# A change to a kernel

A Trainium2 kernel in raw Bass. Each change is traced through the code before it is run; then its result is given, and at the end why.

## The inputs

From the reference program:

~~~python
kernel_name = 'mk_lm_tower_d1_tok_ids1024_r4_4e2a29'
~~~

The reference program's inputs, by name, type and shape:

~~~text
x: int32 [4, 512]
L0_tok_weight: float32 [256, 50257]
L0_tok_bias: float32 [256]
L0_attn_x_r: float32 [1, 1, 256]
L0_attn_x_w: float32 [1, 1, 256]
L0_attn_x_k: float32 [1, 1, 256]
L0_attn_x_v: float32 [1, 1, 256]
L0_attn_x_a: float32 [1, 1, 256]
L0_attn_x_g: float32 [1, 1, 256]
L0_attn_w0: float32 [1, 1, 256]
L0_attn_w1: float32 [256, 64]
L0_attn_w2: float32 [64, 256]
L0_attn_a0: float32 [1, 1, 256]
L0_attn_a1: float32 [256, 64]
L0_attn_a2: float32 [64, 256]
L0_attn_v0: float32 [1, 1, 256]
L0_attn_v1: float32 [256, 32]
L0_attn_v2: float32 [32, 256]
L0_attn_g1: float32 [256, 128]
L0_attn_g2: float32 [128, 256]
L0_attn_k_k: float32 [1, 1, 256]
L0_attn_k_a: float32 [1, 1, 256]
L0_attn_r_k: float32 [4, 64]
L0_attn_Wr: float32 [256, 256]
L0_attn_Wk: float32 [256, 256]
L0_attn_Wv: float32 [256, 256]
L0_attn_Wo: float32 [256, 256]
L0_attn_ln_w: float32 [256]
L0_attn_ln_b: float32 [256]
L0_ffn_w_red: float32 [256, 16]
L0_ffn_wg: float32 [8, 16]
L0_ffn_W1: float32 [8, 256, 512]
L0_ffn_b1: float32 [8, 512]
L0_ffn_W2: float32 [8, 512, 256]
L0_ffn_b2: float32 [8, 256]
~~~

## The kernel

This version passes the check below. Parts that the changes do not touch are left out, as marked.

~~~python
import functools
from contextlib import ExitStack
import concourse.bass as bass
from concourse import mybir
F32 = mybir.dt.float32
U32 = mybir.dt.uint32
ALU = mybir.AluOpType
ACT = mybir.ActivationFunctionType
AX = mybir.AxisListType
B, T, C = 4, 512, 256
H, HS = 4, 64
L = 32
TILES = T // L
CH = 2
SLABS = TILES // CH
BLK = CH * B
NT = BLK * L
UN = CH * H
GR = 2 * H
SL = CH * L
E, HID, G = 8, 512, 16
# ... lines 22 to 24 left out
WB, XB = 4, 8
ROUTE = """scan_t more start tiles end base passed start2 place place2 place3 place_int slot_int slot base_no of_tile owner owner2 esum score spare""".split()
SORTED = TILES + E - 1
# ... lines 28 to 38 stand in the diff
          ("before", 128), ("tile_rows", TILES), ("tile_no", SORTED), ("slots", 128), ("row_no", TILES), ("spare_no", SORTED), ("mixes", 2 * len(MIXES)), ("headed", 2 * len(HEADED)), ("r_k_of", H),
          ("ln_rows", 2 * C)]
def routed(step):
    return ROUTE.index(step) + 1
# ... lines 43 to 52 stand in the diff
        def sem(name):
            return ctx.enter_context(nc.semaphore(name))
        at = [0]
        WORDS = 52000
        arena = ctx.enter_context(nc.sbuf_tensor("arena", [128, WORDS], F32))
        def carve(*dims):
            n = 1
            for d in dims:
                n *= d
            flat = arena[:, at[0]:at[0] + n]
            at[0] += n
            assert at[0] <= WORDS, at[0]
            if len(dims) == 1:
                return flat
            names = "abcdef"[:len(dims)]
            return flat.rearrange(f"p ({' '.join(names)}) -> p {' '.join(names)}",
                                  **{k: d for k, d in zip(names[:-1], dims[:-1])})
        res = xn2 = carve(TILES, C)
        cst = {}
# ... lines 72 to 79 left out
        stats = carve(CH, 6)
        stats2 = carve(TILES, 6)
        moments, moments2 = carve(CH, 2), carve(TILES, 2)
        stdev, rstd = carve(CH), carve(CH)
        stdev2, rstd2, less_mean2 = carve(TILES), carve(TILES), carve(TILES)
# ... lines 85 to 87 left out
        ident = cst["ident"]
        shared = at[0]
        bias_rows = carve(C)
        w_sb = {k: carve(2, C) for k in "rkvo"}
        w1_sb, a1_sb, v1_sb, g1_sb = carve(2, 64), carve(2, 64), carve(2, 32), carve(2, 128)
        w2_sb, a2_sb, v2_sb, g2_sb = carve(C), carve(C), carve(C), carve(C)
        xn = carve(CH, C)
        xT = carve(2, CH + 1, B * L)
        xx = carve(2, NT).rearrange("p a (b t) -> p a b t", b=BLK)
# ... lines 97 to 99 left out
        invp, kP, bP = (carve(GR * SL) for _ in range(3))
        prod = [carve(2, B, SL + 1) for _ in range(2)]
        ar = [carve(2, CH, B, 2 * L) for _ in range(2)]
        state = carve(B, 2, HS)
        v, v2nd, vgate, sig_w, gate, rtv = (carve(CH, C) for _ in range(6))
        vsum, rt = carve(UN), carve(UN)
        vc, gw, qg = ([carve(CH, C) for _ in range(2)] for _ in range(3))
        n_b, m_k = ([carve(UN, 2 * L) for _ in range(2)] for _ in range(2))
        k_tok, b_tok = ([carve(UN, HS) for _ in range(2)] for _ in range(2))
        tu = [carve(2, UN, L) for _ in range(2)]
        y_t = carve(UN, L)
        w_s, sa = carve(C), carve(C)
        ysq, yn, z = carve(CH, C), carve(CH, C), carve(CH, C)
# ... lines 113 to 119 stand in the diff
        wg_sb, wgn, wgsq, wgT, wgs = carve(G), carve(G), carve(G), carve(E), carve(3)
        logits, ex, onehot = carve(TILES, E), carve(TILES, E), carve(TILES, E)
        ones_sb, keep_e = carve(128), carve(E * TILES)
        top, topf = carve(TILES, E), carve(TILES)
# ... lines 124 to 140 left out
        o_b, o_s = ([carve(C) for _ in range(2)] for _ in range(2))
        ps = ctx.enter_context(nc.psum_tensor("ps", [128, 8, 512], F32))
        names = """wg_sum wg_inv fold_ps fold_ok route_ps top_ok route consts_in bias_in wk_in wr_in weights_in ids_in rows_in0 rows_in1 rows_in zeroed m_half w_half s_half biased res_ok stats1_ok
        mom1_ok sd1_ok rstd1_ok lessm_ok xn_ok xT_ps xT_carry xT_ok xx_ok mix_ok k_ps kk_ok sq_ok r_ps v_ps v_ok lv_ps lv_ok
        vd_ok lwa_ps la_ok vga_ps a_ok t1_ok vg_ok vs_ok v2_ok wup_ps sig_ok lg_ps g_ps g_ok cum_ps invp_ok nrm_ps nmax_ok
# ... lines 146 to 152 stand in the diff
        s = {n: sem(n) for n in names}
        block = ctx.enter_context(nc.Block())
        def after(engine, name, n, most=None):
            if n > 0:
                engine.wait_ge(s[name], n if most is None else min(n, most))
        def quarter(b):
            return slice(L * b, L * b + L)
        def half(e):
            return slice(HS * e, HS * e + HS)
# ... lines 162 to 167 left out
        def flat(x):
            return x.rearrange("p a b -> p (a b)")
        def per_unit(x):
            return x.rearrange("p c (h i) -> p (c h) i", h=H)
        @block.sync
# ... lines 173 to 178 stand in the diff
            for dst, src in ((v1_sb, v1), (w1_sb, w1), (a1_sb, a1), (g1_sb, g1)):
                sp.dma_start(dst, src[:, :, :]).then_inc(s["weights_in"], 16)
            for dst, src, rows in ((w2_sb, w2, 65), (a2_sb, a2, 128), (v2_sb, v2, 33), (g2_sb, g2, 128)):
                sp.dma_start(dst[0:rows, :], src[:, :]).then_inc(s["weights_in"], 16)
# ... lines 183 to 190 stand in the diff
                sp.dma_start(of[:, :, 1, :], res[:, i * CH:(i + 1) * CH, :]).then_inc(s["res_kept"], 16)
                sp.wait_ge(s["xn2_ok"], i + 1)
                sp.dma_start(of[:, :, 0, :], xn2[:, i * CH:(i + 1) * CH, :]).then_inc(s["xn2_kept"], 16)
            keep(0)
            for e in range(E):
                sp.dma_start(W2_sb[:, e * HC * C:(e + 1) * HC * C], W2[e]).then_inc(s["w2_in"], 16)
            sp.dma_start(b2_sb, b2[:, :]).then_inc(s["b2_in"], 16)
            for i in range(1, SLABS):
                keep(i)
            def load_w(q):
                if q >= WB:
                    sp.wait_ge(s["pre_ok"], q - WB + 1)
                e = sp.value_load(owner[0:1, q:q + 1], min_val=0, max_val=E - 1)
                sp.dma_start(W1_s[q % WB], W1[bass.ds(e, 1)].rearrange("e p x -> (e p) x")).then_inc(s[f"w1_in{q % WB}"], 16)
            sp.wait_ge(s["owner_u"], 1)
# ... lines 206 to 208 left out
        def _(pool):
# ... lines 210 to 218 left out
            def emit(step, i):
                n, par = i + 1, i % 2
                if step == "F.stats":
                    pool.wait_ge(s["biased"], n)
                    rows = res[:, i * CH:(i + 1) * CH, :]
                    P.tensor_tensor(rows, rows, bias_rows.unsqueeze(1).broadcast_to([128, CH, C]), ALU.add).then_inc(s["res_ok"], 1)
# ... lines 225 to 227 left out
                elif step == "P.vga":
                    pool.wait_ge(s["vg_ok"], n)
                    pool.wait_ge(s["vd_ok"], n)
                    P.tensor_tensor(v2nd, v2nd, vgate, ALU.mult).then_inc(s["vs_ok"], 1)
                    pool.wait_ge(s["vs_ok"], n)
                    P.tensor_tensor(v2nd, v2nd, v, ALU.add).then_inc(s["v2_ok"], 1)
                elif step == "P.g":
                    P.tensor_tensor(gw[par], gate, ln_w.unsqueeze(1).broadcast_to([128, CH, C]), ALU.mult)
                elif step == "P.vc":
                    pool.wait_ge(s["vmean_ok"], n)
                    P.tensor_tensor(per_unit(vc[par]), per_unit(v2nd), vmean.unsqueeze(2).broadcast_to([128, UN, HS]), ALU.subtract).then_inc(s["vc_ok"], 1)
                elif step == "P.q":
                    pool.wait_ge(s["rt_ok"], n)
                    P.tensor_tensor(per_unit(rtv), per_unit(v2nd), rt.unsqueeze(2).broadcast_to([128, UN, HS]), ALU.mult).then_inc(s["rtv_ok"], 1)
                    pool.wait_ge(s["rtv_ok"], n)
# ... lines 243 to 250 stand in the diff
                    P.tensor_tensor(z, yn, qg[par], ALU.add).then_inc(s["z_ok"], 1)
            for step, i in turns():
                emit(step, i)
# ... lines 254 to 258 left out
            pool.wait_ge(s["xn2_kept"], 16 * SLABS)
# ... lines 260 to 272 left out
        def _(act):
# ... lines 274 to 277 left out
            def emit(step, i):
                n, par = i + 1, i % 2
                if step == "F.rstd":
# ... lines 281 to 286 stand in the diff
                    for c in range(CH):
                        last = A.activation(xn[:, c, :], xn[:, c, :], ACT.Identity, scale=rstd[:, c:c + 1], bias=less_mean[:, c:c + 1])
                    last.then_inc(s["xn_ok"], 1)
                elif step == "F.xT":
                    after(act, "mix_ok", 6 * i)
                    A.copy(xT[:, :, 0, :], xT[:, :, CH, :]).then_inc(s["xT_carry"], 1)
                    act.wait_ge(s["xT_carry"], n)
                    act.wait_ge(s["xT_ps"], n)
                    A.copy(xT[:, :, 1:CH + 1, :], ps[:, 0, :].rearrange("p (a c t) -> p a c t", a=2, c=CH)).then_inc(s["xT_ok"], 1)
# ... lines 296 to 304 left out
                elif step == "P.r":
                    act.wait_ge(s["r_ps"], n)
                    A.copy(r, ps[:, 2, :])
                elif step == "P.v":
                    A.preload_act_table_set("sigmoid_and_others")
                    act.wait_ge(s["v_ps"], n)
                    A.copy(flat(v), ps[:, 3, :]).then_inc(s["v_ok"], 1)
# ... lines 312 to 317 stand in the diff
                    A.copy(low_a[64:128, :], ps[64:128, 1, 0:NT]).then_inc(s["la_ok"], 1)
                elif step == "P.vga":
                    act.wait_ge(s["vga_ps"], n)
# ... lines 321 to 327 left out
                    A.activation(flat(vgate), ps[:, 2, :], ACT.Sigmoid).then_inc(s["vg_ok"], 1)
                elif step == "P.wup":
                    act.wait_ge(s["wup_ps"], n)
                    A.activation(flat(sig_w), ps[:, 3, :], ACT.Sigmoid).then_inc(s["sig_ok"], 1)
# ... lines 332 to 335 left out
                elif step == "P.g":
                    act.wait_ge(s["g_ps"], n)
                    A.copy(flat(gate), ps[:, 0, :]).then_inc(s["g_ok"], 1)
                elif step == "P.decay":
# ... lines 340 to 344 left out
                    A.activation(invp, ps[:, 2, :], ACT.Exp, scale=-DECAY).then_inc(s["invp_ok"], 1)
                elif step == "P.norm":
# ... lines 347 to 349 left out
                    A.activation(inv, inv, ACT.Ln, scale=float(2 ** LIFT), bias=lifted_least).then_inc(s["lnk_ok"], 1)
                    act.wait_ge(s["lnk_ok"], n)
                    A.activation(inv, inv, ACT.Exp, scale=-0.5, bias=lift)
                elif step == "P.rt":
                    act.wait_ge(s["rt_ps"], n)
                    after(act, "rtv_ok", i)
                    A.copy(rt, ps[:, 1, 0:UN]).then_inc(s["rt_ok"], 1)
                elif step == "P.tokk":
                    act.wait_ge(s["tokk_ps"], n)
                    A.copy(flat(k_tok[par]), ps[:, 0, :]).then_inc(s["tokk_ok"], 1)
                elif step == "P.tokb":
                    act.wait_ge(s["tokb_ps"], n)
                    A.copy(flat(b_tok[par]), ps[:, 1, :]).then_inc(s["tokb_ok"], 1)
                elif step == "Q.W0":
                    act.wait_ge(s["w_ps"], 2 * i + 1)
                    A.copy(w_s, ps[:, 4, 0:C]).then_inc(s["w_ok"], 1)
                elif step == "Q.A0":
                    act.wait_ge(s["sa_ps"], 2 * i + 1)
                    A.copy(sa, ps[:, 4, C:2 * C]).then_inc(s["sa_ok"], 1)
                elif step == "Q.W1":
                    act.wait_ge(s["w_ps"], 2 * i + 2)
                    A.copy(w_s, ps[:, 4, 0:C]).then_inc(s["w_ok"], 1)
                elif step == "Q.A1":
                    act.wait_ge(s["sa_ps"], 2 * i + 2)
                    A.copy(sa, ps[:, 4, C:2 * C]).then_inc(s["sa_ok"], 1)
                elif step == "O.sq":
                    act.wait_ge(s["y_ps"], 2 * i + 2)
                    A.activation(flat(ysq), ps[:, 5, :], ACT.Square).then_inc(s["ysq_ok"], 1)
                elif step == "O.red":
                    act.wait_ge(s["yvar_ok"], n)
                    A.activation(yrs, yvar, ACT.Ln, scale=1.0 / HS, bias=eps_gn).then_inc(s["lny_ok"], 1)
                    act.wait_ge(s["lny_ok"], n)
                    A.activation(yrs, yrs, ACT.Exp, scale=-0.5).then_inc(s["yrs_ok"], 1)
                elif step == "N.rs":
                    rows = slice(i * CH, (i + 1) * CH)
                    act.wait_ge(s["mom2_ok"], n)
                    A.activation(stdev2[:, rows], moments2[:, rows, 1], ACT.Ln, bias=eps_ln).then_inc(s["sd2_ok"], 1)
                    act.wait_ge(s["sd2_ok"], n)
                    A.activation(rstd2[:, rows], stdev2[:, rows], ACT.Exp, scale=-0.5).then_inc(s["rstd2_ok"], 1)
                elif step == "N.xn":
                    act.wait_ge(s["lessm2_ok"], n)
                    act.wait_ge(s["res_kept"], 16 * n)
# ... lines 392 to 419 stand in the diff
                b = q % 2
                act.wait_ge(s["xsT_ps"], q + 1)
                if q >= 2:
                    act.wait_ge(s["h_ps"], q - 1)
                nc.scalar.copy(x_sT[b], ps[:, b, 0:256].rearrange("p (a t) -> p a t", a=2)).then_inc(s["xsT_ok"], 1)
# ... lines 425 to 436 left out
        def _(dve):
# ... lines 438 to 440 left out
            V.memset(keep_e, 1.0).then_inc(s["ffn_set"], 1)
            dve.wait_ge(s["ffn_set"], 1)
            V.memset(keep_e.rearrange("p (e t) -> p e t", t=TILES)[:, :, 0:1], 0.0).then_inc(s["ffn_set"], 1)
# ... lines 444 to 468 left out
            def emit(step, i):
# ... lines 470 to 529 left out
                elif step == "P.masks":
# ... lines 531 to 538 left out
                    V.tensor_tensor(t_0, t_0, cst["eye"].unsqueeze(1).broadcast_to([128, UN, L]), ALU.add).then_inc(s["t0_ok"], 1)
                    dve.wait_ge(s["t0_ok"], 2 * i + 2)
                    V.transpose(flat(u_0), flat(t_0)).then_inc(s["u_ok"], 1)
                elif step == "Q.X0":
                    dve.wait_ge(s["x_ps"], 4 * i + 1)
                    V.tensor_tensor(y_t, ps[:, 4, 0:UN * L].rearrange("p (u t) -> p u t", u=UN),
                                    cst["low"][:, 0 * L:1 * L].unsqueeze(1).broadcast_to([128, UN, L]), ALU.mult).then_inc(s["x_ok"], 1)
                elif step == "Q.T0":
                    dve.wait_ge(s["t_ps"], 4 * i + 1)
                    V.tensor_tensor(flat(t_m), ps[:, 6, 0:UN * L], flat(t_m), ALU.add).then_inc(s["t_ok"], 1)
                    dve.wait_ge(s["t_ok"], 4 * i + 1)
                    V.transpose(flat(u_m), flat(t_m)).then_inc(s["u_ok"], 1)
                elif step == "Q.X1":
                    dve.wait_ge(s["x_ps"], 4 * i + 2)
                    V.tensor_tensor(y_t, ps[:, 4, 0:UN * L].rearrange("p (u t) -> p u t", u=UN),
                                    cst["low"][:, 1 * L:2 * L].unsqueeze(1).broadcast_to([128, UN, L]), ALU.mult).then_inc(s["x_ok"], 1)
                elif step == "Q.T1":
                    dve.wait_ge(s["t_ps"], 4 * i + 2)
                    V.tensor_tensor(flat(t_m), ps[:, 6, 0:UN * L], flat(t_m), ALU.add).then_inc(s["t_ok"], 1)
                    dve.wait_ge(s["t_ok"], 4 * i + 2)
                    V.transpose(flat(u_m), flat(t_m)).then_inc(s["u_ok"], 1)
                elif step == "Q.X2":
                    dve.wait_ge(s["x_ps"], 4 * i + 3)
                    V.tensor_tensor(y_t, ps[:, 4, 0:UN * L].rearrange("p (u t) -> p u t", u=UN),
                                    cst["low"][:, 2 * L:3 * L].unsqueeze(1).broadcast_to([128, UN, L]), ALU.mult).then_inc(s["x_ok"], 1)
                elif step == "Q.T2":
                    dve.wait_ge(s["t_ps"], 4 * i + 3)
                    V.tensor_tensor(flat(t_m), ps[:, 6, 0:UN * L], flat(t_m), ALU.add).then_inc(s["t_ok"], 1)
                    dve.wait_ge(s["t_ok"], 4 * i + 3)
                    V.transpose(flat(u_m), flat(t_m)).then_inc(s["u_ok"], 1)
                elif step == "Q.X3":
                    dve.wait_ge(s["x_ps"], 4 * i + 4)
                    V.tensor_tensor(y_t, ps[:, 4, 0:UN * L].rearrange("p (u t) -> p u t", u=UN),
                                    cst["low"][:, 3 * L:4 * L].unsqueeze(1).broadcast_to([128, UN, L]), ALU.mult).then_inc(s["x_ok"], 1)
                elif step == "Q.T3":
                    dve.wait_ge(s["t_ps"], 4 * i + 4)
                    V.tensor_tensor(flat(t_m), ps[:, 6, 0:UN * L], flat(t_m), ALU.add).then_inc(s["t_ok"], 1)
# ... lines 576 to 582 stand in the diff
                    whole = prod[par][:, :, :, SL:SL + 1].rearrange("p h b x -> p b h x").broadcast_to([128, B, 2, HS])
                    V.tensor_tensor(state, state, whole, ALU.mult).then_inc(s["s_ok1"], 1)
                elif step == "O.red":
                    dve.wait_ge(s["ysq_ok"], n)
                    V.reduce_sum(yvar, per_unit(ysq), axis=AX.X).then_inc(s["yvar_ok"], 1)
                elif step == "O.yn":
# ... lines 589 to 599 stand in the diff
                        last = V.bn_stats(stats2[:, t, :], res[:, t, :])
                    last.then_inc(s["stats2_ok"], 1)
                    dve.wait_ge(s["stats2_ok"], n)
                    for t in range(i * CH, (i + 1) * CH):
                        last = V.bn_aggr(moments2[:, t, :], stats2[:, t, :])
                    last.then_inc(s["mom2_ok"], 1)
                elif step == "N.lm":
                    rows = slice(i * CH, (i + 1) * CH)
# ... lines 608 to 645 stand in the diff
            dve.wait_ge(s["route"], routed("scan_t"))
            V.tensor_tensor(more, cst["tile_rows"].unsqueeze(1).broadcast_to([128, E, TILES]),
                            upto_t[:, :, TILES - 1:TILES].broadcast_to([128, E, TILES]), ALU.is_lt).then_inc(s["route"], 1)
            V.tensor_tensor(start_t, upto_t, ps[:, 4, 128:256].rearrange("p (e t) -> p e t", e=E), ALU.subtract).then_inc(s["route"], 1)
            dve.wait_ge(s["route"], routed("more"))
            V.reduce_sum(tiles_e, more, axis=AX.X).then_inc(s["route"], 1)
            dve.wait_ge(s["route"], routed("tiles"))
            V.tensor_tensor_scan(end_e, ones_sb[:, 0:E], tiles_e, 0.0, ALU.mult, ALU.add).then_inc(s["route"], 1)
            dve.wait_ge(s["route"], routed("end"))
            V.tensor_tensor(base_e, end_e, tiles_e, ALU.subtract).then_inc(s["route"], 1)
            V.tensor_tensor(passed, end_e.unsqueeze(1).broadcast_to([128, SORTED, E]),
                            cst["tile_no"].unsqueeze(2).broadcast_to([128, SORTED, E]), ALU.is_le).then_inc(s["route"], 1)
            dve.wait_ge(s["route"], routed("base"))
            V.scalar_tensor_tensor(out=start_t, in0=base_e.unsqueeze(2).broadcast_to([128, E, TILES]), scalar=128.0, in1=start_t,
                                   op0=ALU.mult, op1=ALU.add).then_inc(s["route"], 1)
            dve.wait_ge(s["route"], routed("start2"))
            V.tensor_tensor(place_e, ps[:, 4, 0:128].rearrange("p (t e) -> p t e", e=E), start_t.rearrange("p e t -> p t e"),
                            ALU.add).then_inc(s["route"], 1)
            dve.wait_ge(s["route"], routed("place"))
            V.tensor_tensor(place_e, place_e, onehot, ALU.mult).then_inc(s["route"], 1)
            dve.wait_ge(s["route"], routed("place2"))
            V.reduce_sum(place_f, place_e, axis=AX.X).then_inc(s["route"], 1)
# ... lines 668 to 676 left out
            V.scalar_tensor_tensor(out=of_tile, in0=cst["tile_no"].unsqueeze(1).broadcast_to([128, TILES, SORTED]), scalar=128.0,
                                   in1=first_f.unsqueeze(2).broadcast_to([128, TILES, SORTED]), op0=ALU.mult, op1=ALU.is_equal).then_inc(s["route"], 1)
            V.reduce_sum(owner_f, passed, axis=AX.X).then_inc(s["route"], 1)
# ... lines 680 to 704 left out
            def result(q):
# ... lines 706 to 712 left out
                V.scalar_tensor_tensor(out=o_s[b], in0=o_b[b], scalar=row_score[:, q:q + 1], in1=x_s[q % XB][:, 1, :], op0=ALU.mult,
                                       op1=ALU.add).then_inc(s["o2_ok"], 1)
# ... lines 715 to 722 left out
        def _(pe):
# ... lines 724 to 733 left out
            def by_token(w, src, bank):
                for c in range(CH):
                    for kt in range(2):
                        last = mul(ps[:, bank, c * C:(c + 1) * C], src[:, kt, c * 128:(c + 1) * 128], w[:, kt, :], start=kt == 0, stop=kt == 1)
                return last
# ... lines 739 to 742 left out
            def to_tokens(src, bank):
                for c in range(CH):
                    for h2 in range(2):
                        last = nc.tensor.transpose(ps[:, bank, c * C + h2 * 128:c * C + (h2 + 1) * 128], chunk(src, h2, c), ident)
                return last
            def emit(step, i):
                n, par = i + 1, i % 2
# ... lines 750 to 756 stand in the diff
                    last.then_inc(s["xT_ps"], 1)
                elif step == "P.k":
                    if i == 0:
# ... lines 760 to 762 left out
                    headed(w_sb["k"], mix[0], 1).then_inc(s["k_ps"], 1)
                elif step == "P.r":
# ... lines 765 to 767 left out
                    after(pe, "nb_ok", i)
                    headed(w_sb["r"], mix[1], 2).then_inc(s["r_ps"], 1)
                elif step == "P.v":
                    if i == 0:
# ... lines 772 to 780 stand in the diff
                elif step == "P.lwa":
                    pe.wait_ge(s["mix_ok"], 6 * i + 5)
                    pe.wait_ge(s["nmax_ok"], n)
                    for kt in range(2):
                        mul(ps[0:64, 1, 0:NT], w1_sb[:, kt, :], mix[0][:, kt, :], start=kt == 0, stop=kt == 1)
# ... lines 786 to 809 left out
                elif step == "P.norm":
                    pe.wait_ge(s["sq_ok"], n)
                    after(pe, "tokb_ok", i)
                    mul(ps[:, 1, :], cst["ones_bd"], ksq, start=True, stop=True).then_inc(s["nrm_ps"], 1)
                elif step == "P.rt":
                    pe.wait_ge(s["rk_ok"], n)
                    for c in range(CH):
                        for h2 in range(2):
                            last = mul(ps[:, 1, c * H + 2 * h2:c * H + 2 * h2 + 2], chunk(rk, h2, c), r_k_of[:, 2 * h2:2 * h2 + 2], start=True, stop=True)
# ... lines 819 to 824 stand in the diff
                    to_tokens(bP, 1).then_inc(s["tokb_ps"], 1)
                elif step == "P.M":
                    pe.wait_ge(s["bP_ok"], n)
                    for hp in range(2):
                        for part, (src, bank) in enumerate(((bP, 2), (kP, 3))):
                            if hp:
                                pe.wait_ge(s["m_half"], 2 * i + part + 1)
                            for c in range(CH):
                                for h in (hp, hp + 2):
                                    for b in range(B):
                                        u = c * H + h
                                        last = mul(ps[quarter(b), bank, u * 2 * L:(u + 1) * 2 * L], chunk(src, h // 2, c)[half(hp), quarter(b)],
                                                   ar[par][half(hp), h // 2, c, b, :], start=True, stop=True)
                            if not hp:
                                last.then_inc(s["m_half"], 1)
# ... lines 840 to 845 stand in the diff
                            last = mul(ps[q, 4, u * L:(u + 1) * L], n_b[par][q, u, 0:L], u_m[q, u, :], start=True, stop=True)
                    last.then_inc(s["x_ps"], 1)
                elif step == "Q.T0":
# ... lines 849 to 967 left out
                elif step == "Q.W1":
# ... lines 969 to 974 left out
                    pe.wait_ge(s["s_ok0"], n)
# ... lines 976 to 993 left out
                elif step == "Q.A1":
                    pe.wait_ge(s["w_ok"], 2 * i + 2)
                    for h in range(H):
                        for b in range(B):
# ... lines 998 to 1034 stand in the diff
                            last = mul(ps[q, 5, 1 * C + h * HS:1 * C + (h + 1) * HS], n_b[par][q, 1 * H + h, L:2 * L], sa[q, half(h)],
                                       start=False, stop=True)
                    last.then_inc(s["y_ps"], 1)
                elif step == "O.zT":
# ... lines 1039 to 1082 stand in the diff
            for t in range(TILES):
                if t % FT == 0:
                    pe.wait_ge(s["slot_ok"], t // FT + 1)
                last = mm(ps[:, 5, 0:2 * SORTED], at_slot[:, t, :], flat(wanted[:, t]), start=t == 0, stop=t == TILES - 1)
# ... lines 1087 to 1131 left out
    P = "L0_attn_"
# ... lines 1133 to 1187 left out
~~~

## The check

Each version is built for the chip and then run in the instruction-level simulator with its race detector on. The run must end, and the outputs must be finite and agree with the reference within bounds. A version can fail by a data race, a semaphore race, a deadlock, NaN or inf, wrong values, a read of memory that it has not written, or a refusal by the build. The simulator fills memory that was never written with NaN and refuses most reads of bytes that still belong to an earlier tile.

## Change 1, to the kernel above

~~~diff
--- before.py
+++ after.py
@@ -28,11 +28,14 @@
 DECAY = -0.6065306597126334
 LIFT, LN2 = 20, 0.6931471805599453
 LN_EPS, GN_EPS, KEY_LEAST = 1e-5, 0.00064, 1e-24
-ORDER = """Q.X0:0 F.xn:2 P.norm:1 O.red:-1 R.T0:0 Q.T0:0 P.v:1 R.L0:0 Q.X1:0 P.lv:1 R.T1:0 Q.T1:0 P.lwa:1 R.L1:0 F.xT:2 O.yn:-1 N.st:-2
-Q.X2:0 P.vga:1 R.T2:0 F.xx:2 Q.T2:0 R.L2:0 P.key:1 P.wup:1 Q.W0:0 O.zT:-1 P.lg:1 N.rs:-2 Q.X3:0 R.T3:0 P.cum:1 P.vc:1 N.lm:-2 P.decay:1 N.xn:-2
-R.T6:-1 Q.T3:0 P.rt:1 R.L3:0 Q.A0:0 P.kP:1 P.ar:1 P.tokk:1 P.bP:1 Q.S0:0 R.T4:0 P.k:2 P.M:1 F.stats:3 F.rstd:3 P.q:1 O.out:-1 R.L6:-1 R.L4:0
-Q.W1:0 P.g:1 O.add:-1 R.T5:0 Q.A1:0 P.tokb:1 P.masks:1 Q.S1:0 R.L5:0 O.sq:0 P.r:2 R.T7:-2 R.L7:-2 E.norm:0 E.turn:0 E.fold:0""".split()
-EARLY = 2
+ORDER = """E.norm:3 E.turn:3 E.fold:3 E.mean:3
+Q.X0:0 F.xn:2 P.norm:1 O.red:-1 Q.T0:0 P.v:1 R.X:1 Q.X1:0 P.lv:1 Q.T1:0 P.lwa:1 F.xT:2 O.yn:-1 N.st:-2
+Q.X2:0 P.vga:1 F.xx:2 Q.T2:0 P.key:1 P.wup:1 Q.W0:0 O.zT:-1 P.lg:1 E.out:1 N.rs:-2 Q.X3:0 P.cum:1 P.vc:1 N.lm:-2 P.decay:1 N.xn:-2
+Q.T3:0 P.rt:1 Q.A0:0 P.kP:1 P.ar:1 P.tokk:1 P.bP:1 Q.S0:0 P.k:2 P.M:1 F.stats:3 F.rstd:3 P.q:1 O.out:-1
+Q.W1:0 P.g:1 O.add:-1 Q.A1:0 P.tokb:1 P.masks:1 Q.S1:0 O.sq:0 P.r:2 """.split()
+LAST = """Q.X0:7 O.red:6 O.yn:6 Q.T0:7 N.st:5 Q.X1:7 N.rs:5 N.lm:5 Q.T1:7 O.zT:6 N.xn:5 Q.X2:7 Q.T2:7 Q.W0:7 O.out:6 O.add:6 Q.X3:7 N.st:6 Q.T3:7 N.rs:6 N.lm:6
+N.xn:6 Q.A0:7 R.M:5 Q.S0:7 Q.W1:7 R.M:6 Q.A1:7 Q.S1:7 O.sq:7 O.red:7 O.yn:7 O.zT:7 O.out:7 R.M:7 O.add:7 N.st:7 N.rs:7 N.lm:7 N.xn:7""".split()
+CHOICES = {5: (0, 0, 12), 6: (1, 12, 14), 7: (2, 14, 16)}
 MIXES = ["x_k", "x_r", "x_v", "x_w", "x_a", "x_g"]
 HEADED = ["k_k", "k_a", "a0"]
 CONSTS = [("ident", 128), ("ones_bd", 128), ("tri", B * SL), ("within", 2 * L), ("pairs", L), ("eye", L), ("low", 4 * L), ("iota", E),
@@ -43,10 +46,12 @@
 def turns():
     steps = [(step[:step.index(":")], int(step[step.index(":") + 1:])) for step in ORDER]
     least, most = min(ahead for _, ahead in steps), max(ahead for _, ahead in steps)
-    for turn in range(-most, SLABS - least):
+    for turn in range(-most, SLABS - 1):
         for step, ahead in steps:
             if 0 <= turn + ahead < SLABS:
                 yield step, turn + ahead
+    for step in LAST:
+        yield step[:step.index(":")], int(step[step.index(":") + 1:])
 def build(nc, table, tokens, tok_bias, consts, W, w1, w2, a1, a2, v1, v2, g1, g2, w_red, wg, W1, W2, b2, kept, out):
     ctx = ExitStack()
     with ctx:
@@ -113,7 +118,8 @@
         yvar, yrs = carve(UN), carve(UN)
         zT = carve(2, NT)
         attn_end = at[0]
-        xT2 = [carve(2, CH * 128) for _ in range(2)]
+        woT, wz = carve(2, 2, 128), carve(2, E)
+        from_x, std1 = carve(TILES, E), carve(TILES)
         W2_sb = carve(E * HC * C)
         b2_sb = carve(E * C)
         wred_sb, wl = carve(2 * 128), carve(2, E)
@@ -146,7 +152,7 @@
         lnk_ok key_ok rk_ok ar_ok rt_ps rt_ok kP_ok bP_ok tokk_ps tokk_ok tokb_ps tokb_ok vsum_ok vmean_ok vc_ok rtv_ok
         rtvb_ok m_ps nb_ok t0_ok u_ok x_ps x_ok t_ps t_ok w_ps w_ok sa_ps sa_ok s_ps y_ps s_ok0 s_sum s_ok1 ysq_ok yvar_ok
         lny_ok yrs_ok yn_ok yg_ok z_ok zT_ps zT_ok o_ps slab_ok zero_ok ffn_in b2_in w2_in stats2_ok mom2_ok sd2_ok rstd2_ok
-        lessm2_ok xn2_ok wgn_ok xT2_ps xT2_ok lg2_ps
+        lessm2_ok xn2_ok wgn_ok lx_ok lz_ps qg_ok
         logits_ok onehot_ok dif_ok exp_ok ffn_set trash_in res_kept xn2_kept wanted_ok slot_ok
         lists_ok owner_u w1_in0 w1_in1 w1_in2 w1_in3 xs_in0 xs_in1 xs_in2 xs_in3 xs_in4 xs_in5 xs_in6 xs_in7 xsT_ps xsT_ok h_ps pre_ok act_ok o2_ps ob_ok o2_ok
         o_out0 o_out1""".split()
@@ -173,6 +179,8 @@
         def _(sp):
             sp.dma_start(bias_rows, tok_bias[:, :]).then_inc(s["bias_in"], 16)
             sp.dma_start(all_consts, consts[:, :]).then_inc(s["consts_in"], 16)
+            sp.dma_start(wred_sb[0:G, :], w_red[:, :]).then_inc(s["ffn_in"], 16)
+            sp.dma_start(wg_sb[0:E, :], wg[:, :]).then_inc(s["ffn_in"], 16)
             sp.dma_start(w_sb["k"], W[1]).then_inc(s["wk_in"], 16)
             sp.dma_start(w_sb["r"], W[0]).then_inc(s["wr_in"], 16)
             sp.dma_start(w_sb["v"], W[2]).then_inc(s["weights_in"], 16)
@@ -183,8 +191,6 @@
             sp.dma_start(w_sb["o"], W[3]).then_inc(s["weights_in"], 16)
             sp.wait_ge(s["zero_ok"], 1)
             sp.dma_start(kept[0:1, :].rearrange("r (w x) -> r w x", w=2), zero_row[0:1, :].unsqueeze(1).broadcast_to([1, 2, C])).then_inc(s["trash_in"], 16)
-            sp.dma_start(wred_sb[0:G, :], w_red[:, :]).then_inc(s["ffn_in"], 16)
-            sp.dma_start(wg_sb[0:E, :], wg[:, :]).then_inc(s["ffn_in"], 16)
             def keep(i):
                 of = kept[1 + i * CH * 128:1 + (i + 1) * CH * 128, :].rearrange("(c p) (w x) -> p c w x", p=128, w=2)
                 sp.wait_ge(s["slab_ok"], i + 1)
@@ -243,8 +249,10 @@
                     P.tensor_tensor(rtv, rtv, ln_b.unsqueeze(1).broadcast_to([128, CH, C]), ALU.add).then_inc(s["rtvb_ok"], 1)
                     pool.wait_ge(s["rtvb_ok"], n)
                     pool.wait_ge(s["g_ok"], n)
-                    P.tensor_tensor(qg[par], rtv, gate, ALU.mult)
-                elif step == "O.yn":
+                    last = P.tensor_tensor(qg[par], rtv, gate, ALU.mult)
+                    if i == SLABS - 1:
+                        last.then_inc(s["qg_ok"], 1)
+                elif step == "O.yn" and i < SLABS - 1:
                     pool.wait_ge(s["yn_ok"], n)
                     P.tensor_tensor(yn, yn, gw[par], ALU.mult).then_inc(s["yg_ok"], 1)
                     pool.wait_ge(s["yg_ok"], n)
@@ -281,6 +289,7 @@
                     act.wait_ge(s["mom1_ok"], n)
                     A.activation(stdev[:, 0:CH], moments[:, 0:CH, 1], ACT.Ln, bias=eps_ln).then_inc(s["sd1_ok"], 1)
                     act.wait_ge(s["sd1_ok"], n)
+                    A.activation(std1[:, i * CH:(i + 1) * CH], stdev[:, 0:CH], ACT.Exp, scale=0.5)
                     A.activation(rstd[:, 0:CH], stdev[:, 0:CH], ACT.Exp, scale=-0.5).then_inc(s["rstd1_ok"], 1)
                 elif step == "F.xn":
                     act.wait_ge(s["lessm_ok"], n)
@@ -312,6 +321,9 @@
                 elif step == "P.lv":
                     act.wait_ge(s["lv_ps"], n)
                     A.copy(low_v[0:32, :], ps[0:32, 0, 0:NT]).then_inc(s["lv_ok"], 1)
+                    for c in range(CH):
+                        last = A.activation(from_x[:, i * CH + c, :], ps[:, 0, C + c * E:C + (c + 1) * E], ACT.Identity, scale=std1[:, i * CH + c:i * CH + c + 1])
+                    last.then_inc(s["lx_ok"], 1)
                 elif step == "P.lwa":
                     act.wait_ge(s["lwa_ps"], n)
                     A.activation(low_w[0:64, :], ps[0:64, 1, 0:NT], ACT.Tanh)
@@ -392,28 +404,28 @@
                     for t in range(i * CH, (i + 1) * CH):
                         last = A.activation(xn2[:, t, :], res[:, t, :], ACT.Identity, scale=rstd2[:, t:t + 1], bias=less_mean2[:, t:t + 1])
                     last.then_inc(s["xn2_ok"], 1)
-                elif step[:3] == "R.T" and i == SLABS - 1:
-                    j = int(step[3:])
-                    act.wait_ge(s["xT2_ps"], j + 1)
-                    after(act, "lg2_ps", j - 1)
-                    A.copy(flat(xT2[j % 2]), ps[:, j % 2, :]).then_inc(s["xT2_ok"], 1)
-                elif step == "E.norm" and i == EARLY:
+                elif step == "E.norm" and i == 0:
                     act.wait_ge(s["wg_sum"], 3)
                     A.activation(wgs[0:E, 1:2], wgs[0:E, 1:2], ACT.Ln).then_inc(s["wg_inv"], 1)
                     act.wait_ge(s["wg_inv"], 1)
                     A.activation(wgs[0:E, 2:3], wgs[0:E, 1:2], ACT.Exp, scale=-0.5).then_inc(s["wg_inv"], 1)
-                elif step == "E.turn" and i == EARLY:
+                elif step == "E.turn" and i == 0:
                     act.wait_ge(s["fold_ps"], 1)
-                    A.copy(wgT[0:G, :], ps[0:G, 0, 0:E]).then_inc(s["fold_ok"], 1)
-                elif step == "E.fold" and i == EARLY:
+                    A.copy(wgT[0:G, :], ps[0:G, 4, 0:E]).then_inc(s["fold_ok"], 1)
+                elif step == "E.fold" and i == 0:
                     act.wait_ge(s["fold_ps"], 2)
-                    A.copy(flat(wl), ps[:, 0, 0:2 * E]).then_inc(s["fold_ok"], 1)
+                    A.copy(flat(wl), ps[:, 4, 2 * E:4 * E]).then_inc(s["fold_ok"], 1)
+                elif step == "E.out" and i == 0:
+                    act.wait_ge(s["fold_ps"], 4)
+                    A.copy(woT.rearrange("p a b x -> p (a b x)"), ps[:, 4, :]).then_inc(s["fold_ok"], 1)
+                    act.wait_ge(s["fold_ps"], 5)
+                    A.copy(flat(wz), ps[:, 6, 0:2 * E]).then_inc(s["fold_ok"], 1)
                 elif step == "O.zT":
                     act.wait_ge(s["zT_ps"], n)
-                    A.copy(flat(zT), ps[:, 7, :]).then_inc(s["zT_ok"], 1)
+                    A.copy(flat(zT), ps[:, 3 if i == SLABS - 2 else 7, :]).then_inc(s["zT_ok"], 1)
             for step, i in turns():
                 emit(step, i)
-            act.wait_ge(s["dif_ok"], 1)
+            act.wait_ge(s["dif_ok"], 2)
             A.activation(ex, ex, ACT.Exp).then_inc(s["exp_ok"], 1)
             A.preload_act_table_set("gelu_and_others")
             def copy_x(q):
@@ -576,7 +588,7 @@
                 elif step == "Q.S0":
                     dve.wait_ge(s["s_ps"], 2 * i + 1)
                     V.tensor_tensor(state_by, ps_state, state_by, ALU.add).then_inc(s["s_ok0"], 1)
-                elif step == "Q.S1":
+                elif step == "Q.S1" and i < SLABS - 1:
                     dve.wait_ge(s["s_ps"], 2 * i + 2)
                     V.tensor_tensor(state_by, ps_state, state_by, ALU.add).then_inc(s["s_sum"], 1)
                     dve.wait_ge(s["s_sum"], n)
@@ -589,11 +601,22 @@
                     dve.wait_ge(s["yrs_ok"], n)
                     V.scalar_tensor_tensor(out=per_unit(yn), in0=ps[:, 5, :].rearrange("p (u x) -> p u x", u=UN), scalar=1.0,
                                            in1=yrs.unsqueeze(2).broadcast_to([128, UN, HS]), op0=ALU.mult, op1=ALU.mult).then_inc(s["yn_ok"], 1)
+                    if i == SLABS - 1:
+                        dve.wait_ge(s["yn_ok"], n)
+                        dve.wait_ge(s["qg_ok"], 1)
+                        V.tensor_tensor(yn, yn, gw[par], ALU.mult).then_inc(s["yg_ok"], 1)
+                        dve.wait_ge(s["yg_ok"], n)
+                        V.tensor_tensor(z, yn, qg[par], ALU.add).then_inc(s["z_ok"], 1)
+                elif step == "O.out":
+                    rows = slice(i * CH, (i + 1) * CH)
+                    dve.wait_ge(s["lx_ok"], n)
+                    dve.wait_ge(s["lz_ps"], n)
+                    V.tensor_tensor(logits[:, rows, :], ps[:, 6, C:C + CH * E].rearrange("p (t e) -> p t e", e=E), from_x[:, rows, :], ALU.add).then_inc(s["logits_ok"], 1)
                 elif step == "O.add":
                     dve.wait_ge(s["res_ok"], n)
                     dve.wait_ge(s["o_ps"], n)
                     rows = res[:, i * CH:(i + 1) * CH, :].rearrange("p t c -> p (t c)")
-                    V.tensor_tensor(rows, ps[:, 7, :], rows, ALU.add).then_inc(s["slab_ok"], 1)
+                    V.tensor_tensor(rows, ps[:, 3 if i == SLABS - 2 else 7, :], rows, ALU.add).then_inc(s["slab_ok"], 1)
                 elif step == "N.st":
                     dve.wait_ge(s["slab_ok"], n)
                     for t in range(i * CH, (i + 1) * CH):
@@ -608,38 +631,41 @@
                     dve.wait_ge(s["rstd2_ok"], n)
                     V.scalar_tensor_tensor(out=less_mean2[:, rows], in0=moments2[:, rows, 0], scalar=-1.0, in1=rstd2[:, rows], op0=ALU.mult,
                                            op1=ALU.mult).then_inc(s["lessm2_ok"], 1)
-                elif step[:3] == "R.L" and i == SLABS - 1:
-                    j = int(step[3:])
-                    ours = range(j * CH, (j + 1) * CH)
-                    rows = slice(j * CH, (j + 1) * CH)
-                    dve.wait_ge(s["lg2_ps"], j + 1)
-                    V.tensor_copy(logits[:, rows, :], ps[:, 2 + j % 2, 0:CH * E].rearrange("p (t e) -> p t e", e=E)).then_inc(s["logits_ok"], 1)
-                    dve.wait_ge(s["logits_ok"], j + 1)
-                    for t in ours:
+                elif step == "R.M":
+                    j, first, past = CHOICES[i]
+                    rows = slice(first, past)
+                    dve.wait_ge(s["logits_ok"], n)
+                    for t in range(first, past):
                         last = V.max(top[:, t, :], logits[:, t, :])
                     last.then_inc(s["top_ok"], 1)
                     dve.wait_ge(s["top_ok"], 3 * j + 1)
-                    for t in ours:
+                    for t in range(first, past):
                         last = V.max_index(topi[:, t, :], top[:, t, :], logits[:, t, :])
                     last.then_inc(s["top_ok"], 1)
                     dve.wait_ge(s["top_ok"], 3 * j + 2)
                     V.tensor_copy(topf[:, rows], topi[:, rows, 0]).then_inc(s["top_ok"], 1)
                     dve.wait_ge(s["top_ok"], 3 * j + 3)
-                    V.tensor_tensor(onehot[:, rows, :], cst["iota"].unsqueeze(1).broadcast_to([128, CH, E]),
-                                    topf[:, rows].unsqueeze(2).broadcast_to([128, CH, E]), ALU.is_equal).then_inc(s["onehot_ok"], 1)
-                elif step == "E.norm" and i == EARLY:
+                    V.tensor_tensor(onehot[:, rows, :], cst["iota"].unsqueeze(1).broadcast_to([128, past - first, E]),
+                                    topf[:, rows].unsqueeze(2).broadcast_to([128, past - first, E]), ALU.is_equal).then_inc(s["onehot_ok"], 1)
+                elif step == "E.norm" and i == 0:
                     dve.wait_ge(s["ffn_in"], 32)
                     V.tensor_tensor(wgsq[0:E, :], wg_sb[0:E, :], wg_sb[0:E, :], ALU.mult).then_inc(s["wg_sum"], 1)
                     dve.wait_ge(s["wg_sum"], 1)
                     V.reduce_sum(wgs[0:E, 0:1], wgsq[0:E, :], axis=AX.X).then_inc(s["wg_sum"], 1)
                     dve.wait_ge(s["wg_sum"], 2)
                     V.tensor_scalar(wgs[0:E, 1:2], wgs[0:E, 0:1], 1e-8, None, ALU.max).then_inc(s["wg_sum"], 1)
-                elif step == "E.turn" and i == EARLY:
+                elif step == "E.turn" and i == 0:
                     dve.wait_ge(s["wg_inv"], 2)
                     V.tensor_scalar(wgn[0:E, :], wg_sb[0:E, :], wgs[0:E, 2:3], None, ALU.mult).then_inc(s["wgn_ok"], 1)
+                elif step == "E.mean" and i == 0:
+                    dve.wait_ge(s["fold_ps"], 3)
+                    V.scalar_tensor_tensor(out=wl, in0=ps[:, 5, 0:E].unsqueeze(1).broadcast_to([128, 2, E]), scalar=-1.0 / C, in1=wl,
+                                           op0=ALU.mult, op1=ALU.add).then_inc(s["fold_ok"], 1)
             for step, i in turns():
                 emit(step, i)
             V.tensor_tensor(ex, logits, top[:, :, 0:1].broadcast_to([128, TILES, E]), ALU.subtract).then_inc(s["dif_ok"], 1)
+            dve.wait_ge(s["dif_ok"], 1)
+            V.tensor_tensor(ex, ex, rstd2.unsqueeze(2).broadcast_to([128, TILES, E]), ALU.mult).then_inc(s["dif_ok"], 1)
             dve.wait_ge(s["ffn_set"], 2)
             dve.wait_ge(s["route_ps"], 1)
             V.tensor_tensor_scan(upto_t.rearrange("p e t -> p (e t)"), keep_e, ps[:, 4, 128:256], 0.0, ALU.mult, ALU.add).then_inc(s["route"], 1)
@@ -750,7 +776,7 @@
                 t_m, u_m = tu[par][:, 0], tu[par][:, 1]
                 if step == "F.xT":
                     pe.wait_ge(s["xn_ok"], n)
-                    after(pe, "lv_ok", i)
+                    after(pe, "lx_ok", i)
                     for p in range(2):
                         for c in range(CH):
                             last = nc.tensor.transpose(ps[:, 0, p * NT + c * 128:p * NT + (c + 1) * 128], xn[:, c, p * 128:(p + 1) * 128], ident)
@@ -772,9 +798,15 @@
                         pe.wait_ge(s["weights_in"], 16 * 10)
                     pe.wait_ge(s["mix_ok"], 6 * i + 3)
                     by_token(w_sb["v"], mix[2], 3).then_inc(s["v_ps"], 1)
+                elif step == "R.X":
+                    if i == 0:
+                        pe.wait_ge(s["fold_ok"], 3)
+                    after(pe, "g_ok", i)
+                    after(pe, "lx_ok", i)
+                    for c in range(CH):
+                        for p in range(2):
+                            mul(ps[:, 0, C + c * E:C + (c + 1) * E], xT[:, p, c + 1, :], wl[:, p, :], start=p == 0, stop=p == 1)
                 elif step == "P.lv":
-                    if i == EARLY + 2:
-                        pe.wait_ge(s["fold_ok"], 2)
                     for kt in range(2):
                         last = mul(ps[0:32, 0, 0:NT], v1_sb[:, kt, :], mix[2][:, kt, :], start=kt == 0, stop=kt == 1)
                     last.then_inc(s["lv_ps"], 1)
@@ -819,6 +851,7 @@
                     last.then_inc(s["rt_ps"], 1)
                 elif step == "P.tokk":
                     pe.wait_ge(s["kP_ok"], n)
+                    pe.wait_ge(s["lx_ok"], n)
                     to_tokens(kP, 0).then_inc(s["tokk_ps"], 1)
                 elif step == "P.tokb":
                     after(pe, "kk_ok", i + 2, 1 * SLABS)
@@ -840,6 +873,8 @@
                     last.then_inc(s["m_ps"], 1)
                 elif step == "Q.X0":
                     pe.wait_ge(s["u_ok"], 4 * i + 1)
+                    if i == 0:
+                        pe.wait_ge(s["fold_ok"], 5)
                     for u in range(UN):
                         for b in range(B):
                             q = quarter(b)
@@ -998,37 +1033,40 @@
                             q = quarter(b)
                             last = mul(ps[q, 4, C + h * HS:C + (h + 1) * HS], t_m[q, 1 * H + h, :], w_s[q, half(h)], start=True, stop=True)
                     last.then_inc(s["sa_ps"], 1)
-                    after(pe, "slab_ok", i)
-                    for h in range(H):
-                        for b in (0, 1):
-                            q = quarter(b)
-                            last = mul(ps[half(h % 2), 6 + b % 2, b // 2 * 128 + h // 2 * HS:b // 2 * 128 + (h // 2 + 1) * HS], k_tok[par][q, 1 * H + h, :],
-                                       vc[par][q, 1, half(h)], start=h < 2, stop=False)
+                    if i < SLABS - 1:
+                        after(pe, "slab_ok", i)
+                        for h in range(H):
+                            for b in (0, 1):
+                                q = quarter(b)
+                                last = mul(ps[half(h % 2), 6 + b % 2, b // 2 * 128 + h // 2 * HS:b // 2 * 128 + (h // 2 + 1) * HS], k_tok[par][q, 1 * H + h, :],
+                                           vc[par][q, 1, half(h)], start=h < 2, stop=False)
                 elif step == "Q.S1":
                     pe.wait_ge(s["sa_ok"], 2 * i + 2)
-                    for h in range(H):
-                        for b in (0, 1):
-                            q = quarter(b)
-                            last = mul(ps[half(h % 2), 6 + b % 2, b // 2 * 128 + h // 2 * HS:b // 2 * 128 + (h // 2 + 1) * HS], b_tok[par][q, 1 * H + h, :],
-                                       sa[q, half(h)], start=False, stop=True)
-                    last.then_inc(s["s_half"], 1)
+                    if i < SLABS - 1:
+                        for h in range(H):
+                            for b in (0, 1):
+                                q = quarter(b)
+                                last = mul(ps[half(h % 2), 6 + b % 2, b // 2 * 128 + h // 2 * HS:b // 2 * 128 + (h // 2 + 1) * HS], b_tok[par][q, 1 * H + h, :],
+                                           sa[q, half(h)], start=False, stop=True)
+                        last.then_inc(s["s_half"], 1)
                     for h in range(H // 2):
                         for b in range(B):
                             q = quarter(b)
                             last = mul(ps[q, 5, 1 * C + h * HS:1 * C + (h + 1) * HS], n_b[par][q, 1 * H + h, L:2 * L], sa[q, half(h)],
                                        start=False, stop=True)
-                    pe.wait_ge(s["s_half"], 2 * i + 2)
-                    for h in range(H):
-                        for b in (2, 3):
-                            q = quarter(b)
-                            last = mul(ps[half(h % 2), 6 + b % 2, b // 2 * 128 + h // 2 * HS:b // 2 * 128 + (h // 2 + 1) * HS], k_tok[par][q, 1 * H + h, :],
-                                       vc[par][q, 1, half(h)], start=False, stop=False)
-                    for h in range(H):
-                        for b in (2, 3):
-                            q = quarter(b)
-                            last = mul(ps[half(h % 2), 6 + b % 2, b // 2 * 128 + h // 2 * HS:b // 2 * 128 + (h // 2 + 1) * HS], b_tok[par][q, 1 * H + h, :],
-                                       sa[q, half(h)], start=False, stop=True)
-                    last.then_inc(s["s_ps"], 1)
+                    if i < SLABS - 1:
+                        pe.wait_ge(s["s_half"], 2 * i + 2)
+                        for h in range(H):
+                            for b in (2, 3):
+                                q = quarter(b)
+                                last = mul(ps[half(h % 2), 6 + b % 2, b // 2 * 128 + h // 2 * HS:b // 2 * 128 + (h // 2 + 1) * HS], k_tok[par][q, 1 * H + h, :],
+                                           vc[par][q, 1, half(h)], start=False, stop=False)
+                        for h in range(H):
+                            for b in (2, 3):
+                                q = quarter(b)
+                                last = mul(ps[half(h % 2), 6 + b % 2, b // 2 * 128 + h // 2 * HS:b // 2 * 128 + (h // 2 + 1) * HS], b_tok[par][q, 1 * H + h, :],
+                                           sa[q, half(h)], start=False, stop=True)
+                        last.then_inc(s["s_ps"], 1)
                     for h in range(H // 2, H):
                         for b in range(B):
                             q = quarter(b)
@@ -1039,44 +1077,50 @@
                     pe.wait_ge(s["z_ok"], n)
                     for p in range(2):
                         for c in range(CH):
-                            last = nc.tensor.transpose(ps[:, 7, p * NT + c * 128:p * NT + (c + 1) * 128], z[:, c, p * 128:(p + 1) * 128], ident)
+                            last = nc.tensor.transpose(ps[:, 3 if i == SLABS - 2 else 7, p * NT + c * 128:p * NT + (c + 1) * 128], z[:, c, p * 128:(p + 1) * 128], ident)
                     last.then_inc(s["zT_ps"], 1)
-                elif step[:3] == "R.T" and i == SLABS - 1:
-                    j = int(step[3:])
-                    pe.wait_ge(s["xn2_ok"], j + 1)
-                    if j < 2:
-                        pe.wait_ge(s["g_ok" if j == 0 else "tokb_ok"], SLABS)
+                elif step == "E.turn" and i == 0:
+                    pe.wait_ge(s["wgn_ok"], 1)
+                    nc.tensor.transpose(ps[0:G, 4, 0:E], wgn[0:E, :], ident[0:E, 0:E]).then_inc(s["fold_ps"], 1)
+                elif step == "E.fold" and i == 0:
+                    pe.wait_ge(s["fold_ok"], 1)
+                    for p in range(2):
+                        last = mul(ps[:, 4, (2 + p) * E:(3 + p) * E], wred_sb[0:G, p * 128:(p + 1) * 128], wgT[0:G, :], start=True, stop=True)
+                    last.then_inc(s["fold_ps"], 1)
+                elif step == "E.mean" and i == 0:
+                    pe.wait_ge(s["fold_ok"], 2)
+                    pe.wait_ge(s["ffn_set"], 1)
+                    for p in range(2):
+                        last = mul(ps[:, 5, 0:E], ones_sb, wl[:, p, :], start=p == 0, stop=p == 1)
+                    last.then_inc(s["fold_ps"], 1)
+                elif step == "E.out" and i == 0:
+                    pe.wait_ge(s["fold_ok"], 3)
+                    pe.wait_ge(s["weights_in"], 16 * 10)
+                    for p in range(2):
+                        for kt in range(2):
+                            last = nc.tensor.transpose(ps[:, 4, (p * 2 + kt) * 128:(p * 2 + kt + 1) * 128], w_sb["o"][:, kt, p * 128:(p + 1) * 128], ident)
+                    last.then_inc(s["fold_ps"], 1)
+                    pe.wait_ge(s["fold_ok"], 4)
+                    for kt in range(2):
+                        for p in range(2):
+                            last = mul(ps[:, 6, kt * E:(kt + 1) * E], woT[:, p, kt, :], wl[:, p, :], start=p == 0, stop=p == 1)
+                    last.then_inc(s["fold_ps"], 1)
+                elif step == "O.out":
+                    if i == SLABS - 2:
+                        pe.wait_ge(s["t_ok"], 4 * SLABS - 1)
                     else:
-                        pe.wait_ge(s["xT2_ok"], j - 1)
-                    for p in range(2):
-                        for c in range(CH):
-                            last = nc.tensor.transpose(ps[:, j % 2, p * NT + c * 128:p * NT + (c + 1) * 128], xn2[:, j * CH + c, p * 128:(p + 1) * 128], ident)
-                    last.then_inc(s["xT2_ps"], 1)
-                elif step[:3] == "R.L" and i == SLABS - 1:
-                    j = int(step[3:])
-                    pe.wait_ge(s["xT2_ok"], j + 1)
-                    after(pe, "logits_ok", j - 1)
+                        after(pe, "s_ok0", i + 2, 1 * SLABS)
+                    pe.wait_ge(s["zT_ok"], n)
+                    after(pe, "logits_ok", i)
                     for c in range(CH):
                         for p in range(2):
-                            last = mul(ps[:, 2 + j % 2, c * E:(c + 1) * E], xT2[j % 2][:, p, c * 128:(c + 1) * 128], wl[:, p, :], start=p == 0, stop=p == 1)
-                    last.then_inc(s["lg2_ps"], 1)
-                elif step == "E.turn" and i == EARLY:
-                    pe.wait_ge(s["wgn_ok"], 1)
-                    pe.wait_ge(s["g_ok"], i + 2)
-                    nc.tensor.transpose(ps[0:G, 0, 0:E], wgn[0:E, :], ident[0:E, 0:E]).then_inc(s["fold_ps"], 1)
-                elif step == "E.fold" and i == EARLY:
-                    pe.wait_ge(s["fold_ok"], 1)
-                    for p in range(2):
-                        last = mul(ps[:, 0, p * E:(p + 1) * E], wred_sb[0:G, p * 128:(p + 1) * 128], wgT[0:G, :], start=True, stop=True)
-                    last.then_inc(s["fold_ps"], 1)
-                elif step == "O.out":
-                    after(pe, "s_ok0", i + 2, 1 * SLABS)
-                    pe.wait_ge(s["zT_ok"], n)
-                    by_token(w_sb["o"], zT, 7).then_inc(s["o_ps"], 1)
+                            last = mul(ps[:, 6, C + c * E:C + (c + 1) * E], zT[:, p, c * 128:(c + 1) * 128], wz[:, p, :], start=p == 0, stop=p == 1)
+                    last.then_inc(s["lz_ps"], 1)
+                    by_token(w_sb["o"], zT, 3 if i == SLABS - 2 else 7).then_inc(s["o_ps"], 1)
             for step, i in turns():
                 emit(step, i)
             mm = nc.tensor.matmul
-            pe.wait_ge(s["onehot_ok"], SLABS)
+            pe.wait_ge(s["onehot_ok"], 3)
             mm(ps[:, 4, 0:128], cst["before"], onehot.rearrange("p t e -> p (t e)"), start=True, stop=True)
             mm(ps[:, 4, 128:256], ones_sb, onehot.rearrange("p t e -> p e t"), start=True, stop=True).then_inc(s["route_ps"], 1)
             pe.wait_ge(s["wanted_ok"], 1)
~~~

### Trace

1. The diff in order.
- `ORDER` drops R.T/R.L, moves the E steps to turn -3 and adds `R.X:1`, `E.mean:3` and `E.out:1`. `LAST` and `CHOICES` are new.
- `turns()` stops at turn 6 and then plays `LAST`.
- `xT2` (512 words) goes; `woT`, `wz`, `from_x`, `std1` (512+16+128+16) arrive.
- Semaphores `lx_ok`, `lz_ps`, `qg_ok` replace three others.
- `wred_sb` and `wg_sb` load earlier.
- Pool leaves `O.yn:7` to DVE.
- ACT adds `std1`, the `from_x` copy and `E.out`. The folds use banks 4, 5, 6. Slab 6 uses bank 3 for zT and o.
- DVE skips `Q.S1:7`, adds `O.out`, `R.M`, `E.mean` and a second `dif_ok`.
- PE adds `R.X` (bank 0, columns 256..271), `lz` (bank 6, columns 256..271) and the folds. It skips the last state update.

2. Schedule. Turn 6 covers Q:6, O:5, N:4. `LAST` covers Q.X0..Q.S1 of 7, O.red..O.add of 6 and 7, and N of 5, 6 and 7. `O.sq:6` sits in turn 6 and `O.sq:7` in `LAST`. No slab step is missing or doubled.

3. Algebra. `wl` becomes `wl - colsum/C` with C=256, so it sums to zero over channels. Then x·wl = std·(xn·wl), because the mean drops out, and std = exp(0.5·ln(var+eps)) is the exact inverse of `rstd`. For the attention part, `woT[:, p, kt, :]` has output channels of block p on partitions and input channels of block kt in columns, so the product with `wl[:, p, :]` gives Wo·wl for input block kt. The missing factor `rstd2` is positive, so the argmax is unchanged, and `ex` gets it before Exp. ACT waits `dif_ok` 2. The values agree up to rounding.

4. Folds. At turn -3, DVE waits `ffn_in` 32, both full DMA counts. ACT makes `wg_inv` 2, DVE `wgn_ok` 1, PE `fold_ps` 1, ACT `fold_ok` 1, PE 2, ACT 2, PE mean 3, DVE `fold_ok` 3. At turn -1 `E.out` gives `fold_ps` 4, `fold_ok` 4, `fold_ps` 5, `fold_ok` 5. Every increment is answered before the next, though two engines share `fold_ok`. `E.fold` writes columns 16..31 of bank 4, as its copy reads `2 * E:4 * E`. `Q.X0:0` waits `fold_ok` 5 before bank 4 is reused. Bank 5 is read before count 3. The write of `ones_sb` is in left-out lines; PE takes `ffn_set` 1 for it. No cycle appears.

5. Could `ident` be read too early by `E.turn`? The PE preamble is left out. `F.xT` prints only `xn_ok` and `lx_ok` yet uses `ident`, so constants are covered by a preamble or through ACT; `E.turn` also depends on ACT through `wg_inv`. The printed lines show no fault.

6. Bank 0. For slab i, `R.X` follows `P.v`, whose `mix_ok` rests on xT of slab i. It waits `g_ok` i, and ACT's copy of tokk for slab i-1 came before that g copy. `lv` then restarts with columns 0..255; the flag clears bits, not data, as the Trainium skill's PSUM page states, and `R.X` groups are complete. ACT reads both after `lv_ps`. The next transposes, for slab i+1, wait `lx_ok` i+1, and `tokk` waits `lx_ok` n. The xT overwrite by ACT needs `xT_ps`, issued by PE after `R.X`; the carry copy writes only chunk 0, which `R.X` does not read. Closed.

7. `std1` is written and later read on ACT. `F.xn` waits `lessm_ok`, which DVE can raise only after `rstd1_ok`, attached to the ACT instruction after the `std1` write; ACT is strict FIFO by the Trainium skill's TensorE page. It holds for slab 0 and slab 7 alike.

8. Bank 6 in a middle turn, slab 3 current: `O.out` of 2 waits `s_ok0` 4, so DVE has read the state. `lz` lands in columns 256..271. The next bank-6 writer, `Q.A1:3`, waits `slab_ok` 3, raised by DVE after its `O.out` read. No open accumulation is cut, since `Q.A1` opens its group afterwards.

9. Bank 6 in `LAST`: `O.out:6` waits `t_ok` 31 = 4·7+3, the T2 read. The next writer, `Q.T3:7`, depends on the DVE result of `Q.X3:7`, which comes after DVE's `O.out:6` and `O.add:6` reads. For slab 7, `s_ok0` 8 and `logits_ok` 7 are required. Ordered.

10. Bank 3 for slab 6: its last reader is the masks of slab 7, and `Q.X0:7` on PE waits `u_ok` 29, which follows them. ACT copies zT, PE waits `zT_ok`, then DVE adds from bank 3. The test `i == SLABS - 2` is the same on all three engines.

11. DVE's `O.yn:7` reads `gw[1]` after waiting only `qg_ok`. Pool raises that in `P.q:7`, while `P.g:7` writes `gw[1]` later in `ORDER`. Is the write unordered? Pool's `O.yn:6` comes after `P.g:7` and raises `z_ok` 7; PE, ACT and PE again lead to `o_ps` 7, and DVE waits for it in `O.add:6`, ahead of `O.yn:7`. Each Q7 core works FIFO, and that completion covers all cores. The same chain covers reuse of `z` and `yn` and the change of incrementing engine for `z_ok` and `yg_ok`.

12. `R.M`: slab 5 waits `logits_ok` 6 and takes tiles 0..11, slab 6 takes 12..13, slab 7 takes 14..15. `top_ok` thresholds 1..9 fit j=0..2, and PE needs `onehot_ok` 3. `rstd2` of all rows was awaited in `N.lm`. `O.add:7` follows `R.M:7` on DVE, so bank 7 may still be read when routing starts, but routing opens in bank 4.

13. Skipping state at slab 7: PE drops the `s_half` and `s_ps` increments together with its own wait, and DVE drops its `s_ps` wait. Later waiters for them would be in left-out lines; none is printed. The arena grows by 160 words; its total cannot be formed.

14. No fault is found. The riskiest new access is DVE's read of `gw[par]` at slab 7, closed by `dve.wait_ge(s["o_ps"], n)` in `O.add:6`. The remaining doubt is in left-out waits and the arena total. A pass is expected.

Verdict before the run: it passes the check (chance of passing: 82 in 100).

### Result

The version passed the check. It also gave the right result on a Trainium2 chip.

## Why change 1 passed

A near version read memory that it had not written, or went out of bounds:

~~~text
RuntimeError: Attempt to read data for sbuf tensor arena (id: 6) accessed memory that's partially uninitialized
~~~

From that version to this one:

~~~diff
--- before.py
+++ after.py
@@ -36,5 +36,5 @@
 LAST = """Q.X0:7 O.red:6 O.yn:6 Q.T0:7 N.st:5 Q.X1:7 N.rs:5 N.lm:5 Q.T1:7 O.zT:6 N.xn:5 Q.X2:7 Q.T2:7 Q.W0:7 O.out:6 O.add:6 Q.X3:7 N.st:6 Q.T3:7 N.rs:6 N.lm:6
 N.xn:6 Q.A0:7 R.M:5 Q.S0:7 Q.W1:7 R.M:6 Q.A1:7 Q.S1:7 O.sq:7 O.red:7 O.yn:7 O.zT:7 O.out:7 R.M:7 O.add:7 N.st:7 N.rs:7 N.lm:7 N.xn:7""".split()
-CHOICES = {5: (0, 1, 12), 6: (1, 12, 14), 7: (2, 14, 16)}
+CHOICES = {5: (0, 0, 12), 6: (1, 12, 14), 7: (2, 14, 16)}
 MIXES = ["x_k", "x_r", "x_v", "x_w", "x_a", "x_g"]
 HEADED = ["k_k", "k_a", "a0"]
~~~

The easiest break was tile coverage in the routing choice. `R.M` writes `top`, `topi`, `topf` and `onehot` only for tiles `first` to `past`, taken from `CHOICES`. The line `CHOICES = {5: (0, 0, 12), 6: (1, 12, 14), 7: (2, 14, 16)}` gives 12 + 2 + 2 = 16 tiles without gap or overlap. The gates fit: slab 5 waits for `logits_ok` 6, meaning six pairs or tiles 0 to 11, and slabs 6 and 7 wait for 7 and 8.

The near version has `5: (0, 1, 12)`, so tile 0 is skipped. No counter notices, because `top_ok` and `onehot_ok` rise once per stage of `R.M`, on its last instruction, rather than once per tile. PE still passes `pe.wait_ge(s["onehot_ok"], 3)` and reads all of `onehot`. DVE reads `top[:, :, 0:1]` for all tiles in the `ex` subtraction. Both buffers live in `arena`, and the message reports a partially uninitialized read there. It does not name the instruction. The `onehot` matmul is the likely first reader, as DVE still has `O.add:7` and the norm steps before `ex`.

The deciding rule, that bytes must be written before they are read, comes from the check and the message. The ranges come from the code.

The trace in hindsight. The forecast was right. Step 12 decided the place that the near run exposes, with tiles 0..11, 12..13 and 14..15; step 14 ranked `gw[par]` as riskier.

Step 1, "`xT2` (512 words) goes", is false: two buffers of `carve(2, CH * 128)` are 2 × 512 = 1024 words. Step 13, "The arena grows by 160 words", is false: 672 words arrive and 1024 leave, so it shrinks by 352.

Steps 4, 5, 10 and 13 rested partly on left-out lines: the writer of `ones_sb`, the constants wait for `ident`, the masks' reads of bank 3, and any other waiters on `s_half` and `s_ps`. The pass settles these doubts and that of arena space for the simulated run, and the chip result was right.

To carry over. When a change regroups per-slab work into hand-written tile ranges, check that the ranges cover every tile that later whole-buffer reads touch, and that each range's wait covers its inputs. Semaphores that are raised once per stage over a whole range, rather than once per tile, do not reveal a skipped tile.
